# A change to a kernel

A Trainium2 kernel in raw Bass. Each change is traced through the code before it is run; then its result is given, and at the end why.

## The inputs

From the reference program:

~~~python
kernel_name = 'mk_gnn_resnorm_d4_gnn_r32_5db10b'
~~~

The reference program's inputs, by name, type and shape:

~~~text
x: float32 [50000, 64]
src: int32 [50000]
dst: int32 [50000]
edge_attr_2: float32 [50000, 2]
edge_attr_48: float32 [50000, 48]
edge_attr_64: float32 [50000, 64]
edge_weight: float32 [50000]
L0_gnn_W0_1: float32 [64, 64]
L0_gnn_W1_1: float32 [64, 64]
L0_gnn_b1: float32 [64]
L0_gnn_W0_2: float32 [64, 64]
L0_gnn_W1_2: float32 [64, 64]
L0_gnn_b2: float32 [64]
L1_gnn_W1: float32 [48, 64]
L1_gnn_b1: float32 [64]
L1_gnn_W2: float32 [64, 64]
L1_gnn_b2: float32 [64]
L1_gnn_W3: float32 [64, 64]
L1_gnn_b3: float32 [64]
L1_gnn_W4: float32 [64, 64]
L1_gnn_b4: float32 [64]
L2_gnn_W: float32 [64, 64]
L2_gnn_al: float32 [64, 1]
L2_gnn_ar: float32 [64, 1]
L3_gnn_Wq: float32 [3, 64, 64]
L3_gnn_bq: float32 [3, 64]
L3_gnn_Wk: float32 [3, 64, 64]
L3_gnn_bk: float32 [3, 64]
L3_gnn_Wv: float32 [3, 64, 64]
L3_gnn_bv: float32 [3, 64]
L3_gnn_We: float32 [3, 64, 2]
L3_gnn_Wskip: float32 [3, 64, 64]
L3_gnn_bskip: float32 [3, 64]
L3_gnn_gamma: float32 [3, 64]
L3_gnn_beta: float32 [3, 64]
~~~

## The kernel

This version passes the check below. Parts that the changes do not touch are left out, as marked.

~~~python
import concourse.bass as bass
from concourse import mybir
from contextlib import ExitStack, contextmanager
F32 = mybir.dt.float32
I32 = mybir.dt.int32
U32 = mybir.dt.uint32
BF16 = mybir.dt.bfloat16
ALU = mybir.AluOpType
ACT = mybir.ActivationFunctionType
AX = mybir.AxisListType
N = 50000
P = 125
T = N // P
D = 64
W = D + 1
H = 3
F3 = D + 3
# ... lines 18 to 35 left out
def ahead(eng, first, second, nb=NB):
# ... lines 37 to 71 left out
class Chain:
    def __init__(self, eng, sem, per, start=0):
        self.eng, self.sem, self.per, self.start = eng, sem, per, start
    def at(self, b):
# ... lines 76 to 82 left out
class Program:
# ... lines 84 to 87 left out
    def sem(self, ctx, name):
# ... lines 89 to 91 left out
        if nth == len(mine):
            mine.append(self.keep.enter_context(self.nc.semaphore(f"{name}{nth}")))
        return mine[nth]
    def pool_dma_sem(self, name):
        self.count += 1
        return self.keep.enter_context(self.nc.semaphore(f"{name}_{self.count}"))
# ... lines 98 to 108 left out
    def sb(self, ctx, name, shape, dt=F32):
        self.count += 1
        return ctx.enter_context(self.nc.sbuf_tensor(f"{name}_{self.count}", shape, dt))
    def ps(self, ctx, name, shape):
        self.count += 1
        return ctx.enter_context(self.nc.psum_tensor(f"{name}_{self.count}", shape, F32))
# ... lines 115 to 118 left out
def wide(ap, shape):
    return ap.to_broadcast(shape)
def setup(k, keep, span):
    nc, a, sb, sem = k.nc, k.a, k.sb, k.sem
# ... lines 123 to 135 left out
    k.ident = sb(keep, "ident", [P, P])
    k.ones = sb(keep, "ones", [P, P])
    x_all = sb(span, "x_all", [P, T, D])
    with k.stage() as ctx:
# ... lines 140 to 166 left out
        s_x, s_y, s_hv = sem(ctx, "s_x"), sem(ctx, "s_y"), sem(ctx, "s_hv")
# ... lines 168 to 172 left out
        with nc.Block() as block:
            @block.sync
            def _(sp):
# ... lines 176 to 185 left out
                for i in range(XN):
                    sp.wait_ge(s_y, i + 1)
# ... lines 188 to 196 left out
            def _(dve):
# ... lines 198 to 261 left out
                for i in range(XN):
                    q = slice(i * XT, (i + 1) * XT)
                    dve.tensor_tensor(x_all[:, q, :], x_all[:, q, :], wide(k.dinv[:, q].unsqueeze(2), [P, XT, D]), ALU.mult).then_inc(s_y, 1)
# ... lines 265 to 299 left out
class Edges:
# ... lines 301 to 321 left out
    def pool(self, pool, agg):
        k = self.k
        def gather(b, h, r):
# ... lines 325 to 327 left out
            for index, _, _, now in self.gathers:
                pool.tensor_copy(now[:, h, :], cols(index, b)).then_inc(self.s_index, 1)
# ... lines 330 to 406 left out
def filter_edges(k, table):
    nc, a, sb, sem, ps = k.nc, k.a, k.sb, k.sem, k.ps
    HC = HALF * P
    with k.stage() as ctx:
# ... lines 411 to 436 left out
        with nc.Block() as block:
# ... lines 438 to 456 left out
            def _(pe):
                pe.wait_ge(s_w, 8 * 16)
                pe.transpose(pT[0:D, 0, 0:D], w3[:, :], k.ident[0:D, 0:D]).then_inc(s_w34, 1)
# ... lines 460 to 498 left out
            def _(act):
                def body(b, h, r):
# ... lines 501 to 507 left out
                    act.activation(act_in[:, :, :], act_in[:, :, :], ACT.Exp, scale=0.5).then_inc(s_a, 1)
# ... lines 509 to 542 left out
def segment_softmax(k, logits, heads):
    nc, sb, sem = k.nc, k.sb, k.sem
    with k.stage() as ctx:
# ... lines 546 to 553 left out
        with nc.Block() as block:
            @block.vector
            def _(dve):
# ... lines 557 to 559 left out
                for i in range(heads):
# ... lines 561 to 573 left out
                    dve.tensor_tensor(one, one, full[:, :], ALU.subtract).then_inc(s_ready, 1)
# ... lines 575 to 587 left out
    nc, a, sb, sem = k.nc, k.a, k.sb, k.sem
# ... lines 589 to 658 left out
def transformer_logits(k, kept, logits, table):
    nc, a, sb, sem, ps = k.nc, k.a, k.sb, k.sem, k.ps
    HC = HALF * P
    with k.stage() as ctx:
# ... lines 663 to 673 left out
        s_w, s_fold, s_ea, s_v, s_kept, s_T, s_Ts, s_U, s_dot, s_c = (
            sem(ctx, n) for n in ("s_w", "s_fold", "s_ea", "s_v", "s_kept", "s_T", "s_Ts", "s_U", "s_dot", "s_c"))
        with nc.Block() as block:
# ... lines 677 to 700 left out
            def _(pe):
# ... lines 702 to 705 left out
                pe.wait_ge(s_c, 4)
# ... lines 707 to 728 left out
            def _(dve):
                dve.memset(kept[:, :, D + 2:D + 3], 1.0).then_inc(s_c, 1)
                dve.memset(farT[D:D + 1, :, :], 1.0).then_inc(s_c, 1)
                dve.wait_ge(s_ea, 16)
                dve.tensor_copy(kept[:, :, D:D + 2], ea[:, :].rearrange("p (t f) -> p t f", f=2)).then_inc(s_c, 1)
                dve.wait_ge(s_fold, 1)
                dve.tensor_copy(fold[:, :], pU[0:D + 1, 0, 0:W3]).then_inc(s_c, 1)
                dve.wait_ge(s_c, 4)
# ... lines 737 to 750 left out
S = 100
K = 128
TILES = N // S
# ... lines 754 to 760 left out
    sb = k.sb
# ... lines 762 to 773 left out
def windows(k):
    nc, a, sb, sem, ps = k.nc, k.a, k.sb, k.sem, k.ps
    GR = TILES // J
    with k.stage() as ctx:
# ... lines 778 to 808 left out
        at = lambda t, g: bass.IndirectOffsetOnAxis(ap=t[:, g:g + 1].bitcast(U32), axis=0)
        with nc.Block() as block:
            @block.gpsimd
            def _(pool):
# ... lines 813 to 815 left out
                for g in range(GR):
                    pool.indirect_dma_start(row_i[:, g, :], None, a["dst"].rearrange("(p t) -> p t", t=T), at(where_i, g)).then_inc(s_row, 16)
                pool.wait_ge(s_start, 1)
                one = lambda t: t.rearrange("(e o) -> e o", o=1)
                for g in range(GR):
                    for out, src in ((src_i, one(a["src"])), (dst_i, one(a["dst"])), (wgt, one(a["edge_weight"])), (attr, a["edge_attr_2"])):
                        pool.indirect_dma_start(out[:, g, :], None, src, at(start_i, g)).then_inc(s_win, 16)
# ... lines 823 to 829 left out
            def _(pe):
# ... lines 831 to 834 left out
                for g in range(GR):
                    for t in (srcf[:, g, :], dstf[:, g, :], wgt[:, g, :], attr[:, g, :].rearrange("j (e f) -> j f e", f=2)[:, 0, :],
# ... lines 837 to 839 left out
                        pe.transpose(pT[n % 2][:, 0:J], t, k.ident[:, :]).then_inc(s_t, 1)
                        n += 1
                for c in range(T // S):
                    pe.wait_ge(s_tc, n - 1)
                    pe.transpose(pT[n % 2][0:S, 0:P], k.dinv[:, c * S:(c + 1) * S], k.ident[:, :]).then_inc(s_t, 1)
# ... lines 845 to 849 left out
            def _(dve):
# ... lines 851 to 861 left out
                dve.tensor_scalar(diag[:, :], k.ident[:, :], dlast[:, 0:1], None, ALU.mult).then_inc(s_diag, 1)
# ... lines 863 to 904 left out
    def __init__(self, k, ctx, table, width=D):
# ... lines 906 to 925 left out
class Norm:
    def __init__(self, k, ctx, newton=False):
# ... lines 928 to 935 left out
    def first(self, dve, link, r, h):
# ... lines 937 to 958 left out
    def newton_steps(self, pool, h, nth, done):
# ... lines 960 to 966 left out
        for n, step in enumerate(steps):
# ... lines 968 to 970 left out
            pool.wait_ge(self.s_step, done * len(steps) + n + 1)
        pool.sem_inc(self.s_std, 1)
def window_cheb(k, xs, table, w0, w1, bias, outs, skip=None):
    nc, a, sb, sem, ps = k.nc, k.a, k.sb, k.sem, k.ps
    with k.stage() as ctx:
# ... lines 976 to 991 left out
        s_w, s_v, s_xT, s_xTs, s_aTs, s_hot, s_B, s_Bused, s_y, s_one, s_v2, s_leftused = (sem(ctx, n) for n in names)
        s_in = [sem(ctx, "s_in") for _ in range(2)]
        s_left = [sem(ctx, "s_left") for _ in range(2)]
        s_out = [sem(ctx, "s_out") for _ in range(2)]
        with nc.Block() as block:
            @block.sync
            def _(sp):
# ... lines 999 to 1005 left out
                def store(b, h, r):
                    sp.wait_ge(s_y, b + 1)
                    for t, o in zip(y, outs):
                        sp.dma_start(nodes(o, b), t[:, h, :, :]).then_inc(s_out[h], 16)
# ... lines 1010 to 1013 left out
                for h in range(2):
                    sp.wait_ge(s_out[h], 16 * len(outs) * WB // 2)
# ... lines 1016 to 1071 left out
            def _(dve):
# ... lines 1073 to 1082 left out
                def combine(b, h, r):
# ... lines 1084 to 1090 left out
                    if skip is None:
                        if started(r):
                            dve.wait_ge(s_out[h], r * (16 * len(outs)))
                        dve.tensor_scalar(y[0][:, h, :, :], z[:, h, :, :], 0.0, None, ALU.max)
                        c.link(dve.scalar_tensor_tensor(y[1][:, h, :, :], z[:, h, :, :], 0.0, dinv, ALU.max, ALU.mult))
                        dve.sem_inc(s_y, 1)
# ... lines 1097 to 1102 left out
                def finish(b, h, r):
                    c2.at(b)
                    if started(r):
                        dve.wait_ge(s_out[h], r * 16)
                    norm.second(dve, c2.link, z[:, h, :, :], h, y[0][:, h, :, :], b + 1)
                    dve.sem_inc(s_y, 1)
# ... lines 1109 to 1113 left out
def window_filter(k, x, out):
    nc, a, sb, sem, ps = k.nc, k.a, k.sb, k.sem, k.ps
# ... lines 1116 to 1118 left out
    with k.stage() as ctx:
# ... lines 1120 to 1152 left out
        (s_w, s_w34, s_fold, s_we, s_one, s_two, s_v, s_Z, s_E, s_H, s_G, s_soft, s_used, s_msg, s_hot,
         s_Gused, s_rstd, s_y, s_mv, s_out, s_tick, s_low, s_exp, s_ln) = (sem(ctx, n) for n in names)
# ... lines 1155 to 1158 left out
        with nc.Block() as block:
            @block.sync
            def _(sp):
# ... lines 1162 to 1186 left out
                sp.wait_ge(s_out, 16 * WB // 2)
# ... lines 1188 to 1197 left out
            def _(pe):
                pe.wait_ge(s_w, 8 * 16)
                pe.transpose(pZ[0:D, 0, 0:D], w3[:, :], k.ident[0:D, 0:D]).then_inc(s_w34, 1)
# ... lines 1201 to 1241 left out
            def _(act):
# ... lines 1243 to 1248 left out
                def finish(b, h, r):
                    if h == 1:
                        act.wait_ge(s_rstd, r + 1)
                        if started(r):
                            act.wait_ge(s_out, r * 16)
                        for u in range(2 * U):
                            ins = act.activation(y[:, u // U, u % U, :], z[:, u // U, u % U, :], ACT.Identity, bias=shift[:, u:u + 1], scale=rstd[:, u:u + 1])
                        ins.then_inc(s_y, 1)
                        act.wait_ge(s_y, r + 1)
                        act.dma_start(pair(r), y[:, :, :, :].rearrange("i h u d -> i (h u) d")).then_inc(s_out, 16)
                stagger(act, WB, (1, softplus), (-2, finish))
            @block.vector
            def _(dve):
# ... lines 1262 to 1299 left out
                def one_hots(b, h, r):
                    if started(r):
                        dve.wait_ge(s_G, b - 1)
                    dve.tensor_tensor(hot[:, h, :, :], wide(k.iota_s[:, :].unsqueeze(1), [K, U, S]),
                                      wide(k.w_rel[:, bass.ds(b * U, U)].unsqueeze(2), [K, U, S]), ALU.is_equal).then_inc(s_hot, 1)
                def combine(b, h, r):
# ... lines 1306 to 1309 left out
                    if started(r):
                        dve.wait_ge(s_y, r)
# ... lines 1312 to 1339 left out
def attention(k, x, out):
    nc, a, sb, sem, ps = k.nc, k.a, k.sb, k.sem, k.ps
    B = 10
    HB = B // 2
    NBATCH = TILES // B
    GT = 2 * B
    NG = TILES // GT
    RB, XB = 6, 6
    LB = 3
    STEPS = NBATCH + LB + 2
    with k.stage() as ctx:
# ... lines 1351 to 1367 left out
        relp = sb(ctx, "relp", [GT, NG, K])
        cont = sb(ctx, "cont", [GT, NG, K + 1])
        pen = sb(ctx, "pen", [GT, NG, K + 1])
# ... lines 1371 to 1378 left out
        names = ("s_w", "s_load", "s_pen", "s_oh", "s_al", "s_dot", "s_S", "s_T", "s_m", "s_exp", "s_sums", "s_P", "s_Ps", "s_hot", "s_msg", "s_A",
                 "s_aTs", "s_B", "s_Bused", "s_var", "s_rstd", "s_ln", "s_std", "s_y", "s_out", "s_v", "s_used")
        (s_w, s_relp, s_pen, s_hotT, s_er, s_E, s_logit, s_LT, s_shifted, s_exp, s_al, s_alT, s_alpha, s_hot, s_ra, s_A,
         s_aT, s_B, s_z, s_var, s_rstd, s_ln, s_scale, s_y, s_out, s_v, s_el) = (sem(ctx, n) for n in names)
# ... lines 1383 to 1386 left out
        with nc.Block() as block:
            @block.sync
            def _(sp):
# ... lines 1390 to 1404 left out
                sp.wait_ge(s_out, 16 * NG)
# ... lines 1406 to 1415 left out
            def _(pe):
# ... lines 1417 to 1430 left out
                def turn_alpha(g):
                    pe.wait_ge(s_al, g + 1)
                    pe.transpose(pL[:, K:K + GT], al[:, :], k.ident[0:GT, 0:GT]).then_inc(s_alT, 1)
# ... lines 1434 to 1450 left out
                for st in range(STEPS):
                    b = st - LB
# ... lines 1453 to 1462 left out
            def _(act):
                act.preload_act_table_set("natural_log_exp_and_others")
                def exps(g):
                    act.wait_ge(s_shifted, g + 1)
                    act.activation(ex[:, :], ex[:, :], ACT.Exp).then_inc(s_exp, 1)
# ... lines 1468 to 1478 left out
                def root(g):
# ... lines 1480 to 1482 left out
                    act.activation(rstd[:, g % 2, :], rstd[:, g % 2, :], ACT.Exp, scale=-0.5).then_inc(s_rstd, 1)
                def normalise(g):
                    act.wait_ge(s_scale, g + 1)
                    if g:
                        act.wait_ge(s_out, 16 * g)
                    for u in range(GT):
                        ins = act.activation(y[:, u, :], z[:, g % 2, u // B, u % B, :], ACT.Identity, bias=shift[:, g % 2, u:u + 1], scale=rstd[:, g % 2, u:u + 1])
                    ins.then_inc(s_y, 1)
                    act.wait_ge(s_y, g + 1)
                    act.dma_start(tiles(out, g * GT, GT), y[:, :, :]).then_inc(s_out, 16)
                for st in range(STEPS):
                    b = st - LB
                    if b >= 2 and b % 2 == 0:
                        root(b // 2 - 1)
                    if st % 2 == 0 and 2 <= st <= NBATCH:
                        exps(st // 2 - 1)
# ... lines 1499 to 1502 left out
                    if b >= 2 and b % 2 == 0:
                        normalise(b // 2 - 1)
            @block.vector
            def _(dve):
                v = Chain(dve, s_v, 0)
                v.at(0)
                link = v.link
                dve.wait_ge(s_w, 48)
                def node_terms(b):
# ... lines 1512 to 1514 left out
                    link(dve.tensor_tensor(eprod[:, b % 2, :, :], xg[:, b % XB, :, :], wide(war[:, :].unsqueeze(1), [S, B, D]), ALU.mult))
# ... lines 1516 to 1519 left out
                def one_hots(b):
                    if b >= 2:
                        dve.wait_ge(s_A, 2 * b - 2)
                    dve.tensor_tensor(hot[:, b % 2, :, :], wide(k.iota_s[:, :].unsqueeze(1), [K, B, S]),
                                      wide(k.w_rel[:, b * B:(b + 1) * B].unsqueeze(2), [K, B, S]), ALU.is_equal).then_inc(s_hot, 1)
                def edge_terms(b):
                    dve.wait_ge(s_rows[b % RB], 16 * B * (b // RB + 1))
                    link(dve.tensor_tensor(prod[:, b % 2, :, :], rows[:, b % RB, :, :], wide(wal[:, :].unsqueeze(1), [K, B, D]), ALU.mult))
# ... lines 1528 to 1535 left out
                def maxima(g):
# ... lines 1537 to 1540 left out
                    dve.tensor_tensor(ex[:, :], lt, full[:, :], ALU.subtract).then_inc(s_shifted, 1)
# ... lines 1542 to 1549 left out
                def weigh(b):
                    g = b // 2
                    dve.wait_ge(s_alpha, g + 1)
                    if b >= 2:
                        dve.wait_ge(s_A, 2 * b - 2)
                    dve.tensor_tensor(ra[:, b % 2, :, :], rows[:, b % RB, :, :], wide(alpha[:, g % 2, (b % 2) * B:(b % 2 + 1) * B].unsqueeze(2), [K, B, D]), ALU.mult).then_inc(s_ra, 1)
                def combine(b):
                    g = b // 2
                    dve.wait_ge(s_B, b + 1)
                    if g >= 2:
                        dve.wait_ge(s_y, g - 1)
# ... lines 1561 to 1589 left out
                for st in range(STEPS):
                    b = st - LB
                    if 1 <= b <= NBATCH:
                        combine(b - 1)
                    if 0 <= b < NBATCH:
                        weigh(b)
# ... lines 1596 to 1610 left out
def transformer(k, x, out):
    nc, a, sb, sem, ps = k.nc, k.a, k.sb, k.sem, k.ps
    HD = H * D
    Q = 4
    QUADS, PAIRS = TILES // Q, TILES // 2
    GT = 20
    GP, NG = GT // 2, TILES // GT
    UT = 10
# ... lines 1619 to 1627 stand in the diff
        xg = sb(ctx, "xg", [S, XG, GT, W])
        hotT = sb(ctx, "hotT", [S, 2, UT * K])
        hot = sb(ctx, "hot", [K, 2, UT, S])
        xd = sb(ctx, "xd", [K, 2, 2, W])
        prod = sb(ctx, "prod", [K, 2, 2, H, W])
        logits = sb(ctx, "logits", [K, 2, H, GT])
        alpha = sb(ctx, "alpha", [K, 2, H, GT])
        value = sb(ctx, "value", [K, VP, 2, HD])
# ... lines 1636 to 1638 left out
        cen = sb(ctx, "cen", [S, 2, GT, D])
        sq = sb(ctx, "sq", [S, 2, GT, D])
        mean, ssq, rstd, tmp = (sb(ctx, n, [S, 2, GT]) for n in ("mean", "ssq", "rstd", "tmp"))
        cont = sb(ctx, "cont", [H * GT, NG, K + 1])
        pen = sb(ctx, "pen", [H * GT, NG, K + 1])
        top, full, ex, run, al = (sb(ctx, n, [H * GT, K]) for n in ("top", "full", "ex", "run", "al"))
        wq = sb(ctx, "wq", [D, H, W])
        wk = sb(ctx, "wk", [D, H, F3])
# ... lines 1647 to 1652 stand in the diff
        relp = o[0:H * GT, :, :, :].rearrange("p a b c -> p (a b c)")[:, 0:NG * K].rearrange("p (g e) -> p g e", e=K)
        pR = ps(ctx, "pR", [F3, 512])
        pY = [ps(ctx, "pY", [K, 2, 512]) for _ in range(2)]
        pD = ps(ctx, "pD", [K, 512])
        pO = ps(ctx, "pO", [S, 512])
        pX = ps(ctx, "pX", [K, 512])
        names = ("s_w", "s_one", "s_fold", "s_c", "s_pen", "s_load", "s_attr", "s_R", "s_Rs", "s_oh", "s_hot", "s_dot", "s_U", "s_Z", "s_Vs", "s_ready", "s_S",
                 "s_T", "s_m", "s_exp", "s_al", "s_P", "s_Ps", "s_msg", "s_xT", "s_xTs", "s_O", "s_Oused", "s_v", "s_zc", "s_stack", "s_var", "s_rstd",
                 "s_std", "s_sums", "s_part", "s_leftused", "s_kept", "s_y", "s_out", "s_ln")
        (s_w, s_one, s_fold, s_c, s_pen, s_relp, s_attr, s_R, s_Rs, s_hotT, s_hot, s_D, s_Ds, s_Y, s_value, s_prod, s_L, s_LT, s_shift, s_exp, s_al, s_alT,
         s_alpha, s_vw, s_X, s_Xs, s_O, s_Os, s_v, s_cen, s_sq, s_var, s_rstd, s_norm, s_gam, s_next, s_oused, s_res, s_y, s_out, s_ln) = (sem(ctx, n) for n in names)
        s_rows = [k.pool_dma_sem("s_rows") for _ in range(RQ)]
        s_rel, s_xg = [sem(ctx, "s_rel") for _ in range(2)], [sem(ctx, n) for n in ("s_in", "s_in", "s_left", "s_left")]
        loads = [(late[D:W, i, :], a["L3_gnn_beta"][i, :].unsqueeze(0)) for i in range(H - 1)]
        loads.append((beta[:, :], a["L3_gnn_beta"][H - 1, :].partition_broadcast(S)))
        for i in range(H):
            loads += [(wq[:, i, 0:D], a["L3_gnn_Wq"][i, :, :]), (wq[:, i, D:W], a["L3_gnn_bq"][i, :].unsqueeze(1)),
                      (wk[:, i, 0:D], a["L3_gnn_Wk"][i, :, :]), (wk[:, i, D:D + 2], a["L3_gnn_We"][i, :, :]),
                      (wk[:, i, D + 2:F3], a["L3_gnn_bk"][i, :].unsqueeze(1)),
                      (nat[:, i, 0:D], a["L3_gnn_Wv"][i, :, :]), (nat[:, i, D:D + 2], a["L3_gnn_We"][i, :, :]),
                      (nat[:, i, D + 2:F3], a["L3_gnn_bv"][i, :].unsqueeze(1)),
# ... lines 1674 to 1692 stand in the diff
        def turned_x(st):
            return sum(n_x(i) is not None for i in range(st))
        with nc.Block() as block:
            @block.sync
            def _(sp):
                for t, w in loads:
                    sp.dma_start(t, w).then_inc(s_w, 16)
                for i in range(H):
# ... lines 1701 to 1707 left out
                def load_x(g):
                    if g >= XG:
                        sp.wait_ge(s_res, g - XG + 1)
# ... lines 1711 to 1714 left out
                for st in range(STEPS):
                    if st % GP == 7 and st // GP + 1 < NG:
                        load_x(st // GP + 1)
                    if st % UP == 1 and 1 <= st // UP < NU - 1:
                        load_rel(st // UP + 1)
                sp.wait_ge(s_out, 16 * NG)
            @block.gpsimd
            def _(pool):
# ... lines 1723 to 1731 left out
                def scale_and_add(g, i):
                    c, t = cen[:, g % 2, :, :], sq[:, g % 2, :, :]
                    n = norms.index((g, i)) + 1
                    pool.wait_ge(s_norm, n)
                    pool.tensor_tensor(c, c, wide(gamma[:, i, :].unsqueeze(1), [S, GT, D]), ALU.mult).then_inc(s_gam, 1)
                    pool.wait_ge(s_gam, scaled.index((g, i)) + 1)
                    if i < H - 1:
                        pool.tensor_tensor(t, c, o[:, g % 2, :, (i + 1) * D:(i + 2) * D], ALU.add).then_inc(s_next, 1)
                        if i == H - 2:
                            pool.wait_ge(s_next, scaled.index((g, i)) + 1)
                            pool.sem_inc(s_oused, 1)
                    else:
                        pool.tensor_tensor(c, c, wide(beta[:, :].unsqueeze(1), [S, GT, D]), ALU.add).then_inc(s_next, 1)
                for q in range(RQ):
                    gather(q)
# ... lines 1747 to 1753 stand in the diff
            def _(pe):
# ... lines 1755 to 1765 stand in the diff
                    if q:
                        pe.wait_ge(s_Rs, q)
                    for u in range(Q):
                        ins = pe.transpose(pR[:, u * K:(u + 1) * K], rows[:, q % RQ, u, :], k.ident128[:, :])
                    ins.then_inc(s_R, 1)
                def spread(p):
                    pe.wait_ge(s_hotT, p // UP + 1)
                    pe.wait_ge(s_xg[p // GP % XG], 16 * (p // GP // XG + 1))
                    if p:
                        pe.wait_ge(s_Ds, p)
                    for i in range(2):
                        t = 2 * p + i
                        ins = pe.matmul(pD[:, i * W:(i + 1) * W], hotT[:, p // UP % 2, t % UT * K:(t % UT + 1) * K], xg[:, p // GP % XG, t % GT, :], start=True, stop=True)
                    ins.then_inc(s_D, 1)
                def products(p):
# ... lines 1781 to 1783 left out
                    for i in range(2):
                        t = 2 * p + i
                        ins = pe.matmul(pY[p % 2][:, i, 0:Y3 + HD], rowsT[:, t // Q % 2, t % Q, :], wyv[:, :], start=True, stop=True)
                    ins.then_inc(s_Y, 1)
                def turn_x(q, st):
                    if q:
                        pe.wait_ge(s_Xs, q)
                    if st >= GP:
                        pe.wait_ge(s_shift, min(st // GP, NG))
                    if st >= GP + 2:
                        pe.wait_ge(s_alpha, min((st - 2) // GP, NG))
                    for u in range(Q):
                        t = q * Q + u
                        ins = pe.transpose(pX[0:W, u * S:(u + 1) * S], xg[:, t // GT % XG, t % GT, :], k.ident[0:S, 0:S])
                    ins.then_inc(s_X, 1)
                def sums(p):
# ... lines 1800 to 1802 left out
                    if p:
                        pe.wait_ge(s_Os, p)
                    for i in range(2):
                        t = 2 * p + i
                        pe.matmul(pO[:, i * HD:(i + 1) * HD], hot[:, p // UP % 2, t % UT, :], vw[:, p % 2, i, :], start=True, stop=False)
                        ins = pe.matmul(pO[:, i * HD:(i + 1) * HD], xT[:, t // Q % 2, t % Q, :], ws[:, :], start=False, stop=True)
                    ins.then_inc(s_O, 1)
                def turn_logits(g):
                    pe.wait_ge(s_L, (g + 1) * GP)
                    if g:
                        pe.wait_ge(s_alpha, g)
                    done = turned_x(g * GP + GP)
                    if done:
                        pe.wait_ge(s_Xs, done)
                    pe.transpose(pX[0:H * GT, 0:K], logits[:, g % 2, :, :].rearrange("e i u -> e (i u)"), k.ident128[:, :]).then_inc(s_LT, 1)
                def turn_alpha(g):
                    pe.wait_ge(s_al, g + 1)
                    pe.wait_ge(s_shift, g + 1)
                    done = turned_x(g * GP + GP + 2)
                    if done:
                        pe.wait_ge(s_Xs, done)
                    pe.transpose(pX[:, K:K + H * GT], al[:, :], k.ident[0:H * GT, 0:H * GT]).then_inc(s_alT, 1)
                turn_rows(0)
                for st in range(STEPS):
                    p = st - LB
                    if st % 2 == 0 and st // 2 + 1 < QUADS:
                        turn_rows(st // 2 + 1)
                    if st < PAIRS:
                        spread(st)
                    g, n = divmod(st, GP)
                    if n == 0 and 1 <= g <= NG:
                        turn_logits(g - 1)
                    if n == 2 and 1 <= g <= NG:
                        turn_alpha(g - 1)
                    if 0 <= p < PAIRS:
                        sums(p)
                    if st < PAIRS:
# ... lines 1840 to 1843 left out
            def _(act):
                act.preload_act_table_set("natural_log_exp_and_others")
                act.wait_ge(s_fold, 1)
                act.activation(wyv[:, 0:Y3], pY[0][0:F3, 0, 0:Y3], ACT.Copy)
                act.activation(wyv[:, Y3:Y3 + HD], pY[1][0:F3, 0, 0:HD], ACT.Copy).then_inc(s_c, 1)
# ... lines 1849 to 1858 left out
                def copy_value(p):
# ... lines 1860 to 1862 left out
                    act.activation(value[:, p % VP, :, :], pY[p % 2][:, :, Y3:Y3 + HD], ACT.Copy).then_inc(s_value, 1)
# ... lines 1864 to 1868 left out
                def copy_out(p):
                    act.wait_ge(s_O, p + 1)
                    g, t = p // GP, 2 * p % GT
                    if g >= 2:
                        act.wait_ge(s_oused, g - 1)
                    act.activation(o[:, g % 2, t:t + 2, :].rearrange("i u d -> i (u d)"), pO[:, 0:2 * HD], ACT.Copy).then_inc(s_Os, 1)
                def exps(g):
                    act.wait_ge(s_shift, g + 1)
                    act.activation(ex[:, :], ex[:, :], ACT.Exp, scale=float(D) ** -0.5).then_inc(s_exp, 1)
                def copy_alpha(g):
                    act.wait_ge(s_alT, g + 1)
                    if g >= 2:
# ... lines 1881 to 1889 stand in the diff
                    act.activation(rstd[:, g % 2, :], ssq[:, g % 2, :], ACT.Ln).then_inc(s_ln, 1)
                    act.wait_ge(s_ln, n)
                    act.activation(rstd[:, g % 2, :], rstd[:, g % 2, :], ACT.Exp, scale=-0.5).then_inc(s_rstd, 1)
                def store(g):
                    act.wait_ge(s_y, g + 1)
                    act.dma_start(tiles(out, g * GT, GT), cen[:, g % 2, :, :]).then_inc(s_out, 16)
                copy_rows(0)
                for st in range(STEPS):
                    p = st - LB
                    if st % 2 == 0 and st // 2 + 1 < QUADS:
                        copy_rows(st // 2 + 1)
                    if st < PAIRS:
                        copy_spread(st)
                    g, n = divmod(st, GP)
                    if n == 2 and 1 <= g <= NG:
# ... lines 1905 to 1924 stand in the diff
                dve.wait_ge(s_relp, 16 * H)
                dve.wait_ge(s_pen, 1)
                dve.tensor_tensor(cont[:, :, 1:K], relp[:, :, 1:K], relp[:, :, 0:K - 1], ALU.is_equal).then_inc(s_pen, 1)
                dve.wait_ge(s_pen, 2)
                dve.tensor_scalar(pen[:, :, :], cont[:, :, :], -1.0, BIG, ALU.add, ALU.mult).then_inc(s_pen, 1)
                dve.wait_ge(s_fold, 1)
                dve.wait_ge(s_w, 16 * len(loads))
                dve.tensor_copy(ws[:, :], pO[0:W, 0:HD]).then_inc(s_pen, 1)
                dve.wait_ge(s_pen, 4)
                dve.tensor_tensor(ws[D:W, D:HD], ws[D:W, D:HD], late[D:W, :, :].rearrange("o i d -> o (i d)"), ALU.add).then_inc(s_c, 1)
                v = Chain(dve, s_v, 0)
                v.at(0)
# ... lines 1937 to 1940 left out
                def one_hots(u):
                    if u >= 2:
                        dve.wait_ge(s_O, (u - 1) * UP)
                    dve.tensor_tensor(hot[:, u % 2, :, :], wide(k.iota_s[:, :].unsqueeze(1), [K, UT, S]),
                                      wide(k.w_rel[:, u * UT:(u + 1) * UT].unsqueeze(2), [K, UT, S]), ALU.is_equal).then_inc(s_hot, 1)
                def dots(p):
                    g, t = p // GP, 2 * p % GT
                    dve.wait_ge(s_value, p + 1)
                    dve.wait_ge(s_Ds, p + 1)
                    if g >= 2 and p % GP == 0:
                        dve.wait_ge(s_LT, g - 1)
                    if p >= 2:
                        dve.wait_ge(s_L, p - 1)
                    dve.tensor_tensor(prod[:, p % 2, :, :, :], pY[p % 2][:, :, 0:Y3].rearrange("e u (i d) -> e u i d", i=H),
                                      wide(xd[:, p % 2, :, :].unsqueeze(2), [K, 2, H, W]), ALU.mult).then_inc(s_prod, 1)
                    dve.wait_ge(s_prod, p + 1)
                    dve.tensor_reduce(logits[:, g % 2, :, t:t + 2].rearrange("e i u -> e u i"), prod[:, p % 2, :, :, :], AX.X, ALU.add).then_inc(s_L, 1)
                def maxima(g):
# ... lines 1959 to 1962 left out
                    dve.tensor_tensor(ex[:, :], lt, full[:, :], ALU.subtract).then_inc(s_shift, 1)
# ... lines 1964 to 1970 left out
                    dve.tensor_tensor(al[:, :], ex[:, :], top[:, :], ALU.mult).then_inc(s_al, 1)
                def weigh(p):
                    g, t = p // GP, 2 * p % GT
                    dve.wait_ge(s_alpha, g + 1)
                    dve.wait_ge(s_value, p + 1)
                    if p >= 2:
                        dve.wait_ge(s_O, p - 1)
                    for i in range(2):
# ... lines 1979 to 2005 stand in the diff
                    b = g % 2
                    v_, r, t = ssq[:, b, :], rstd[:, b, :], tmp[:, b, :]
                    dve.wait_ge(s_rstd, summed.index((g, i)) + 1)
                    link(dve.tensor_tensor(t, r, r, ALU.mult))
# ... lines 2010 to 2017 stand in the diff
                    if st % UP == 2 and st // UP + 1 < NU:
# ... lines 2019 to 2039 stand in the diff
    link(dve.tensor_scalar(mean, mean, 1.0 / D, None, ALU.mult))
    link(dve.tensor_tensor(r, r, wide(mean.unsqueeze(2), [P, G, D]), ALU.subtract))
    link(dve.tensor_tensor(tmp, r, r, ALU.mult))
    link(dve.tensor_reduce(var, tmp, AX.X, ALU.add))
    link(dve.tensor_scalar(var, var, 1.0 / D, eps, ALU.mult, ALU.add))
    dve.sem_inc(s_var, 1)
    dve.wait_ge(s_std, nth)
    link(dve.reciprocal(var, var))
    link(dve.tensor_tensor(out, r, wide(var.unsqueeze(2), [P, G, D]), ALU.mult))
def node_pass(k, kind, xs, agg_used, weights, bias, outs, skip=None):
    nc, a, sb, sem, ps = k.nc, k.a, k.sb, k.sem, k.ps
# ... lines 2051 to 2053 left out
    with k.stage() as ctx:
# ... lines 2055 to 2066 left out
        pO = ps(ctx, "pO", [P, G * D])
        s_w, s_v, s_f, s_T, s_Ts, s_O, s_var, s_std, s_y, s_stack, s_a = (
            sem(ctx, n) for n in ("s_w", "s_v", "s_f", "s_T", "s_Ts", "s_O", "s_var", "s_std", "s_y", "s_stack", "s_a"))
        s_in = [sem(ctx, "s_in") for _ in range(2)]
        s_out = [sem(ctx, "s_out") for _ in range(2)]
        n_in = 1 + (xs is not None) + (skip is not None)
        n_w = len(weights) + (bias is not None) + (kind == "filter")
        with nc.Block() as block:
            @block.sync
            def _(sp):
# ... lines 2077 to 2088 left out
                def store(b, h, r):
                    sp.wait_ge(s_y, b + 1)
                    for t, o in zip(y, outs):
                        sp.dma_start(rows(o[0], b, o[1]), t[:, h, :, :]).then_inc(s_out[h], 16)
                ahead(sp, load, store)
                for h in range(2):
                    sp.wait_ge(s_out[h], 16 * len(outs) * NB // 2)
            if product:
                @block.tensor
                def _(pe):
                    pe.wait_ge(s_w, 16 * n_w)
                    def transposes(b, h, r):
# ... lines 2101 to 2104 left out
                        for u in range(G):
                            ins = pe.transpose(pT[:, u // HALF, (u % HALF) * P:(u % HALF + 1) * P], stack[:, h, u, :], k.ident[:, :])
                        ins.then_inc(s_T, 1)
                    def products(b, h, r):
# ... lines 2109 to 2112 left out
                        for u in range(G):
                            last = bias is None
                            ins = pe.matmul(pO[:, u * D:(u + 1) * D], stackT[:, u // HALF, (u % HALF) * P:(u % HALF + 1) * P], w[:, :], start=True, stop=last)
                            if not last:
                                ins = pe.matmul(pO[:, u * D:(u + 1) * D], k.ones[0:1, :], brow[:, :], start=False, stop=True)
# ... lines 2118 to 2135 left out
            def _(dve):
                first = Chain(dve, s_f, {"attend": 3, "filter": 1}.get(kind, 1))
                c = Chain(dve, s_v, {"cheb1": 2, "cheb2": 9, "filter": 11, "attend": 9}[kind])
                dve.wait_ge(s_w, 16 * n_w)
                def stacking(b, h, r):
                    first.at(b)
                    dve.wait_ge(s_in[h], r * (16 * n_in) + 16 * n_in)
                    if kind == "filter":
                        first.link(dve.tensor_tensor(left[:, h, :, :], left[:, h, :, :], agg[:, h, :, 0:D], ALU.add))
                    elif kind == "attend":
                        den = stat[:, 2, :]
                        first.link(dve.tensor_scalar(den, agg[:, h, :, D], 1e-30, None, ALU.max))
                        first.link(dve.reciprocal(den, den))
                        first.link(dve.tensor_tensor(stack[:, h, :, :], agg[:, h, :, 0:D], wide(den.unsqueeze(2), [P, G, D]), ALU.mult))
                    else:
                        first.link(dve.scalar_tensor_tensor(stack[:, h, :, D:2 * D], agg[:, h, :, 0:D], -1.0, wide(cols(k.dinv, b).unsqueeze(2), [P, G, D]), ALU.mult, ALU.mult))
                    first.end()
                    dve.sem_inc(s_stack, 1)
                def rest(b, h, r):
                    c.at(b)
                    po = pO[:, :].rearrange("p (u d) -> p u d", d=D)
                    if product:
                        dve.wait_ge(s_O, b + 1)
                    if started(r):
                        dve.wait_ge(s_out[h], r * (16 * len(outs)))
                    if kind == "cheb1":
                        c.link(dve.tensor_scalar(y[0][:, h, :, :], po, 0.0, None, ALU.max))
                        dve.sem_inc(s_a, 1)
                        c.link(dve.tensor_tensor(y[1][:, h, :, :], y[0][:, h, :, :], wide(cols(k.dinv, b).unsqueeze(2), [P, G, D]), ALU.mult))
                    elif kind == "filter":
                        norm_steps(k, dve, c.link, left[:, h, :, :], tmp[:, :, :], stat, s_var, s_std, b + 1, y[0][:, h, :, :])
                        c.link(dve.tensor_tensor(tmp[:, :, :], y[0][:, h, :, :], wide(arow[:, :].unsqueeze(1), [P, G, D]), ALU.mult))
# ... lines 2168 to 2173 left out
                    dve.sem_inc(s_y, 1)
                    c.end()
                ahead(dve, stacking, rest)
def transformer_nodes(k, x, agg3, out):
    nc, a, sb, sem, ps = k.nc, k.a, k.sb, k.sem, k.ps
    HC = HALF * P
    with k.stage() as ctx:
        agg = sb(ctx, "agg", [P, 2, G, H, F3])
        xin = sb(ctx, "xin", [P, 2, G, W])
        aggT = sb(ctx, "aggT", [F3, H, P])
        aggT2 = sb(ctx, "aggT2", [F3, H, P])
        xT = sb(ctx, "xT", [W, P])
        xT2 = sb(ctx, "xT2", [W, P])
        nat = sb(ctx, "nat", [D, H, F3 + W])
        wv = sb(ctx, "wv", [F3, H, D])
# ... lines 2189 to 2197 left out
        pT = [ps(ctx, "pT", [F3, 512]) for _ in range(2)]
        pO = [ps(ctx, "pO", [P, 512]) for _ in range(2)]
        names = ("s_w", "s_wT", "s_wc", "s_v", "s_f", "s_T", "s_Ts", "s_O", "s_Oc", "s_var", "s_std", "s_y", "s_stack", "s_one", "s_part", "s_o3")
        s_w, s_wT, s_wc, s_v, s_f, s_T, s_Ts, s_O, s_Oc, s_var, s_std, s_y, s_stack, s_one, s_part, s_o3 = (sem(ctx, n) for n in names)
        s_in = [sem(ctx, "s_in") for _ in range(2)]
        s_out = [sem(ctx, "s_out") for _ in range(2)]
        aT, xTs = [aggT, aggT2], [xT, xT2]
        with nc.Block() as block:
            @block.sync
            def _(sp):
                for i in range(H):
                    for t, src in ((nat[:, i, 0:D], a["L3_gnn_Wv"][i, :, :]), (nat[:, i, D:D + 2], a["L3_gnn_We"][i, :, :]),
                                   (nat[:, i, D + 2:F3], a["L3_gnn_bv"][i, :].unsqueeze(1)),
                                   (nat[:, i, F3:F3 + D], a["L3_gnn_Wskip"][i, :, :]), (nat[:, i, F3 + D:F3 + W], a["L3_gnn_bskip"][i, :].unsqueeze(1)),
# ... lines 2212 to 2217 left out
                def store(b, h, r):
                    sp.wait_ge(s_y, b + 1)
                    sp.dma_start(rows(out, b, D), y[:, h, :, :]).then_inc(s_out[h], 16)
                ahead(sp, load, store)
                for h in range(2):
                    sp.wait_ge(s_out[h], 16 * NB // 2)
            @block.tensor
            def _(pe):
                pe.wait_ge(s_w, 16 * 7 * H)
                for i in range(H):
                    if i:
                        pe.wait_ge(s_wc, 2 * i)
                    pe.transpose(pT[0][0:F3, 0:D], nat[:, i, 0:F3], k.ident[0:D, 0:D])
                    pe.transpose(pT[1][0:W, 0:D], nat[:, i, F3:F3 + W], k.ident[0:D, 0:D]).then_inc(s_wT, 1)
                pe.wait_ge(s_wc, 2 * H)
                def body(b, h, r):
                    pe.wait_ge(s_stack, b + 1)
                    def turn(u):
# ... lines 2236 to 2239 left out
                        for j in range(H):
                            pe.transpose(pT[i][:, j * P:(j + 1) * P], agg[:, h, u, j, :], k.ident[:, :])
                        pe.transpose(pT[i][0:W, H * P:H * P + P], xin[:, h, u, :], k.ident[:, :]).then_inc(s_T, 1)
                    def product(u):
# ... lines 2244 to 2248 left out
                        pe.matmul(pO[i][:, 0:H * D], xTs[i][:, :], ws[:, :], start=True, stop=False, skip_group_check=True)
                        for j in range(H):
                            ins = pe.matmul(pO[i][:, j * D:(j + 1) * D], aT[i][:, j, :], wv[:, j, :], start=False, stop=True, skip_group_check=True)
# ... lines 2252 to 2259 left out
            def _(act):
                for i in range(H):
                    act.wait_ge(s_wT, i + 1)
                    act.activation(wv[:, i, :], pT[0][0:F3, 0:D], ACT.Copy).then_inc(s_wc, 1)
                    act.activation(ws[:, i * D:(i + 1) * D], pT[1][0:W, 0:D], ACT.Copy).then_inc(s_wc, 1)
                def body(b, h, r):
                    for u in range(G + 1):
# ... lines 2267 to 2275 left out
                        if u:
# ... lines 2277 to 2280 left out
                            act.activation(o3[:, u - 1, :], pO[i][:, 0:H * D], ACT.Copy).then_inc(s_Oc, 1)
# ... lines 2282 to 2286 left out
            def _(dve):
                first = Chain(dve, s_f, 3)
# ... lines 2289 to 2291 left out
                def stacking(b, h, r):
                    first.at(b)
                    dve.wait_ge(s_in[h], r * 32 + 32)
                    first.link(dve.tensor_scalar(den[:, :, :], agg[:, h, :, :, F3 - 1], 1e-30, None, ALU.max))
                    first.link(dve.reciprocal(den[:, :, :], den[:, :, :]))
                    first.link(dve.tensor_tensor(agg[:, h, :, :, :], agg[:, h, :, :, :], wide(den[:, :, :].unsqueeze(3), [P, G, H, F3]), ALU.mult))
                    first.end()
                    dve.sem_inc(s_stack, 1)
                def rest(b, h, r):
# ... lines 2301 to 2313 left out
                    if started(r):
                        dve.wait_ge(s_out[h], r * 16)
                    norm_steps(k, dve, c.link, s, tmp[:, :, :], stat, s_var, s_std, b * (H + 1) + H + 1, y[:, h, :, :])
                    dve.sem_inc(s_y, 1)
# ... lines 2318 to 2325 left out
        k.scaled = table("scaled", D)
# ... lines 2327 to 2384 left out
~~~

## The check

Each version is built for the chip and then run in the instruction-level simulator with its race detector on. The run must end, and the outputs must be finite and agree with the reference within bounds. A version can fail by a data race, a semaphore race, a deadlock, NaN or inf, wrong values, a read of memory that it has not written, or a refusal by the build. The simulator fills memory that was never written with NaN and refuses most reads of bytes that still belong to an earlier tile.

## Change 1, to the kernel above

~~~diff
--- before.py
+++ after.py
@@ -1619,9 +1619,9 @@
     UP, NU = UT // 2, TILES // UT
     RQ, VP, XG = 3, 16, 4
     LB = 14
-    CHAIN = LB + GP
+    CHAIN = LB + GP + 1
     Y3 = H * W
-    STEPS = PAIRS + LB + 20
+    STEPS = PAIRS + LB + 24
     with k.stage() as ctx:
         rows = sb(ctx, "rows", [K, RQ, Q, F3])
         rowsT = sb(ctx, "rowsT", [F3, 2, Q, K])
@@ -1647,6 +1647,7 @@
         nat = sb(ctx, "nat", [D, H, F3 + W])
         wyv = sb(ctx, "wyv", [F3, Y3 + HD])
         ws = sb(ctx, "ws", [W, HD])
+        centring = sb(ctx, "centring", [D, D])
         late = sb(ctx, "late", [W, H - 1, D])
         gamma = sb(ctx, "gamma", [S, H, D])
         beta = sb(ctx, "beta", [S, D])
@@ -1674,19 +1675,13 @@
                       (nat[:, i, F3:F3 + D], a["L3_gnn_Wskip"][i, :, :]), (nat[:, i, F3 + D:F3 + W], a["L3_gnn_bskip"][i, :].unsqueeze(1)),
                       (gamma[:, i, :], a["L3_gnn_gamma"][i, :].partition_broadcast(S))]
         tiles = lambda dram, t, n: dram.rearrange("(j i) d -> i j d", i=S)[:, t:t + n, 0:D]
-        def norm_at(st, first):
-            g, n = divmod(st - CHAIN - first, GP)
-            found = []
-            for back in range(2):
-                if 0 <= g - back < NG:
-                    i, rest = divmod(n + back * GP, 4)
-                    if rest == 0 and i < H + 1:
-                        found.append((g - back, i))
-            return found
-        centred = [x_ for st in range(STEPS) for x_ in norm_at(st, 0)]
-        summed = [x_ for st in range(STEPS) for x_ in norm_at(st, 1)]
-        norms = [x_ for st in range(STEPS) for x_ in norm_at(st, 2) if x_[1] < H]
-        scaled = [x_ for st in range(STEPS) for x_ in norm_at(st, 3) if x_[1] < H]
+        PIECES = {"mean": {1: 3, 2: 9, 3: 14}, "centre": {1: 4, 2: 10, 3: 16}, "square": {0: -1, 1: 4, 2: 10, 3: 16},
+                  "variance": {0: 0, 1: 6, 2: 11, 3: 17}, "scale": {0: 1, 1: 7, 2: 12, 3: 18}}
+        def due(what, st):
+            return [(g, i) for i, at in PIECES[what].items() for g, rest in [divmod(st - CHAIN - at, GP)] if rest == 0 and 0 <= g < NG]
+        centred, squared, summed, normed = ([x_ for st in range(STEPS) for x_ in due(what, st)] for what in ("centre", "square", "variance", "scale"))
+        norms = [x_ for x_ in normed if x_[1] < H]
+        scaled = norms
         def n_x(st):
             q, odd = divmod(st - LB + 1, 2)
             return q if not odd and 0 <= q < QUADS else None
@@ -1747,7 +1742,7 @@
                 for st in range(STEPS):
                     if st % 2 == 0 and st // 2 + RQ < QUADS:
                         gather(st // 2 + RQ)
-                    for g, i in norm_at(st, 3):
+                    for g, i in due("scale", st):
                         if i < H:
                             scale_and_add(g, i)
             @block.tensor
@@ -1755,11 +1750,16 @@
                 pe.wait_ge(s_w, 16 * len(loads))
                 for i in range(H):
                     pe.matmul(pY[0][0:F3, 0, i * W:(i + 1) * W], wk[:, i, :], wq[:, i, :], start=True, stop=True)
-                    pe.transpose(pY[1][0:F3, 0, i * D:(i + 1) * D], nat[:, i, 0:F3], k.ident[0:D, 0:D])
-                    ins = pe.transpose(pO[0:W, i * D:(i + 1) * D], nat[:, i, F3:F3 + W], k.ident[0:D, 0:D])
+                    if i:
+                        pe.transpose(pY[1][0:F3, 0, i * D:(i + 1) * D], nat[:, i, 0:F3], k.ident[0:D, 0:D])
+                        ins = pe.transpose(pO[0:W, i * D:(i + 1) * D], nat[:, i, F3:F3 + W], k.ident[0:D, 0:D])
+                    else:
+                        pe.wait_ge(s_c, 1)
+                        pe.matmul(pY[1][0:F3, 0, 0:D], nat[:, 0, 0:F3], centring[:, :], start=True, stop=True)
+                        pe.matmul(pO[0:W, 0:D], nat[:, 0, F3:F3 + W], centring[:, :], start=True, stop=True)
                 ins.then_inc(s_fold, 1)
                 pe.wait_ge(s_one, 2)
-                pe.wait_ge(s_c, 2)
+                pe.wait_ge(s_c, 3)
                 def turn_rows(q):
                     pe.wait_ge(s_rows[q % RQ], 16 * Q * (q // RQ + 1))
                     pe.wait_ge(s_attr, q + 1)
@@ -1881,9 +1881,15 @@
                         act.wait_ge(s_vw, (g - 1) * GP)
                     act.activation(alpha[:, g % 2, :, :].rearrange("e i u -> e (i u)"), pX[:, K:K + H * GT], ACT.Copy).then_inc(s_alpha, 1)
                 def square(g, i):
-                    n = centred.index((g, i)) + 1
-                    act.wait_ge(s_cen, n)
-                    act.activation(sq[:, g % 2, :, :], cen[:, g % 2, :, :], ACT.Square).then_inc(s_sq, 1)
+                    if i:
+                        act.wait_ge(s_cen, centred.index((g, i)) + 1)
+                        cur = cen[:, g % 2, :, :]
+                    else:
+                        act.wait_ge(s_Os, (g + 1) * GP)
+                        if g >= 2:
+                            act.wait_ge(s_y, g - 1)
+                        cur = o[:, g % 2, :, 0:D]
+                    act.activation(sq[:, g % 2, :, :], cur, ACT.Square).then_inc(s_sq, 1)
                 def root(g, i):
                     n = summed.index((g, i)) + 1
                     act.wait_ge(s_var, n)
@@ -1905,20 +1911,21 @@
                         copy_alpha(g - 1)
                     if 0 <= p < PAIRS:
                         copy_out(p)
+                    if n == 0 and 1 <= g <= NG:
+                        exps(g - 1)
                     if st < PAIRS:
                         copy_value(st)
                     if n_x(st) is not None:
                         copy_x(n_x(st))
-                    if n == 0 and 1 <= g <= NG:
-                        exps(g - 1)
-                    for c, i in norm_at(st, 0):
+                    for c, i in due("square", st):
                         square(c, i)
-                    for c, i in norm_at(st, 1):
+                    for c, i in due("variance", st):
                         root(c, i)
-                    if (st - CHAIN) % GP == 5 and 0 <= (st - CHAIN - 15) // GP < NG and st >= CHAIN + 15:
-                        store((st - CHAIN - 15) // GP)
+                    if (st - CHAIN) % GP == 9 and 0 <= (st - CHAIN - 19) // GP < NG:
+                        store((st - CHAIN - 19) // GP)
             @block.vector
             def _(dve):
+                dve.tensor_scalar(centring[:, :], k.ident[0:D, 0:D], 1.0 / D, None, ALU.subtract).then_inc(s_c, 1)
                 dve.memset(rows[:, :, :, D + 2:F3], 1.0).then_inc(s_one, 1)
                 dve.memset(xg[:, :, :, D:W], 1.0).then_inc(s_one, 1)
                 dve.memset(cont[:, :, :], 0.0).then_inc(s_pen, 1)
@@ -1979,27 +1986,21 @@
                         ins = dve.tensor_tensor(vw[:, p % 2, i, :].rearrange("e (i d) -> e i d", i=H), value[:, p % VP, i, :].rearrange("e (i d) -> e i d", i=H),
                                                 wide(alpha[:, g % 2, :, t + i].unsqueeze(2), [K, H, D]), ALU.mult)
                     ins.then_inc(s_vw, 1)
-                def centre(g, i):
+                def means(g, i):
                     b = g % 2
-                    if i == 0:
-                        dve.wait_ge(s_Os, (g + 1) * GP)
-                        if g >= 2:
-                            dve.wait_ge(s_out, 16 * (g - 1))
-                        cur = o[:, b, :, 0:D]
-                    else:
-                        cur = sq[:, b, :, :]
-                    if 0 < i < H:
-                        dve.wait_ge(s_next, scaled.index((g, i - 1)) + 1)
+                    cur = sq[:, b, :, :]
+                    dve.wait_ge(s_next, scaled.index((g, i - 1)) + 1)
                     if i == H:
-                        dve.wait_ge(s_next, scaled.index((g, i - 1)) + 1)
                         link(dve.scalar_tensor_tensor(cur, cen[:, b, :, :], 0.0, xg[:, g % XG, :, 0:D], ALU.max, ALU.add))
                         dve.sem_inc(s_res, 1)
                     link(dve.tensor_reduce(mean[:, b, :], cur, AX.X, ALU.add))
                     link(dve.tensor_scalar(mean[:, b, :], mean[:, b, :], 1.0 / D, None, ALU.mult))
-                    dve.tensor_tensor(cen[:, b, :, :], cur, wide(mean[:, b, :].unsqueeze(2), [S, GT, D]), ALU.subtract).then_inc(s_cen, 1)
+                def centre(g, i):
+                    b = g % 2
+                    dve.tensor_tensor(cen[:, b, :, :], sq[:, b, :, :], wide(mean[:, b, :].unsqueeze(2), [S, GT, D]), ALU.subtract).then_inc(s_cen, 1)
                 def variance(g, i):
                     b = g % 2
-                    dve.wait_ge(s_sq, centred.index((g, i)) + 1)
+                    dve.wait_ge(s_sq, squared.index((g, i)) + 1)
                     link(dve.tensor_reduce(ssq[:, b, :], sq[:, b, :, :], AX.X, ALU.add))
                     dve.tensor_scalar(ssq[:, b, :], ssq[:, b, :], 1.0 / D, EPS, ALU.mult, ALU.add).then_inc(s_var, 1)
                 def normalise(g, i):
@@ -2010,8 +2011,11 @@
                     link(dve.tensor_tensor(t, t, v_, ALU.mult))
                     link(dve.tensor_scalar(t, t, -0.5, 1.5, ALU.mult, ALU.add))
                     link(dve.tensor_tensor(r, r, t, ALU.mult))
+                    if i == 0 and g >= 2:
+                        dve.wait_ge(s_out, 16 * (g - 1))
+                    cur = cen[:, b, :, :] if i else o[:, b, :, 0:D]
                     done = s_norm if i < H else s_y
-                    dve.tensor_tensor(cen[:, b, :, :], cen[:, b, :, :], wide(r.unsqueeze(2), [S, GT, D]), ALU.mult).then_inc(done, 1)
+                    dve.tensor_tensor(cen[:, b, :, :], cur, wide(r.unsqueeze(2), [S, GT, D]), ALU.mult).then_inc(done, 1)
                 one_hots_T(0)
                 for st in range(STEPS):
                     p = st - LB
@@ -2019,21 +2023,23 @@
                         one_hots_T(st // UP + 1)
                     if st % UP == 3 and 0 <= (st - LB + 1) // UP + 1 < NU and st >= LB - UP - 1:
                         one_hots((st - LB + 1) // UP + 1)
-                    if 0 <= p + 1 < PAIRS:
-                        weigh(p + 1)
-                    if st < PAIRS:
-                        dots(st)
                     g, n = divmod(st, GP)
                     if n == 0 and 1 <= g <= NG:
                         maxima(g - 1)
-                    if n == 1 and 1 <= g <= NG:
+                    if 0 <= p + 1 < PAIRS:
+                        weigh(p + 1)
+                    for c, i in due("scale", st):
+                        normalise(c, i)
+                    if st < PAIRS:
+                        dots(st)
+                    if n == 0 and 1 <= g <= NG:
                         weights(g - 1)
-                    for c, i in norm_at(st, 0):
+                    for c, i in due("mean", st):
+                        means(c, i)
+                    for c, i in due("centre", st):
                         centre(c, i)
-                    for c, i in norm_at(st, 1):
+                    for c, i in due("variance", st):
                         variance(c, i)
-                    for c, i in norm_at(st, 2):
-                        normalise(c, i)
 def norm_steps(k, dve, link, r, tmp, stat, s_var, s_std, nth, out, eps=EPS):
     mean, var = stat[:, 0, :], stat[:, 1, :]
     link(dve.tensor_reduce(mean, r, AX.X, ALU.add))
~~~

### Trace

1. Hunks in order.
- Constants: `CHAIN = LB + GP + 1` = 14+10+1 = 25; `STEPS` = 250+14+24 = 288.
- New SBUF tile `centring` [64,64], 256 bytes per partition.
- `norm_at` becomes `PIECES`/`due`, with the lists centred, squared, summed, normed, norms and scaled.
- Pool loop uses `due("scale", st)`.
- PE preamble: for i = 0, two transposes become matmuls with `centring` into pY[1] and pO; `s_c` waits become 1 and 3.
- ACT `square`: i = 0 reads `o[..., 0:D]`, waiting on `s_Os` and `s_y`.
- ACT loop: `exps` moves ahead of `copy_value`; store moves.
- DVE: writes `centring`, incrementing `s_c`; `centre` splits into `means` and `centre` for i ≥ 1; `normalise` for i = 0 reads `o` and waits on `s_out`; loop order changes.

2. Preamble arithmetic. `centring` = I − 1/64. The matmul gives lhsT.T @ rhs, so `nat[:, 0, 0:F3]` [64,67] against [64,64] yields [67,64], each row with its mean over d removed. `nat[:, 0, F3:F3+W]` yields [65,64] likewise. These rows include the value bias and skip bias. Head 0 output is alpha-weighted value plus skip, both linear in these columns, so `o[..., 0:D]` is already centred. `late` is added only to `ws[D:W, D:HD]`, which leaves head 0 alone. Dropping mean and subtraction for i = 0 keeps the result.

3. Can `s_c >= 1` be met by another increment? ACT's and DVE's other printed increments follow `wait_ge(s_fold, 1)`, and `s_fold` comes from the PE's i = 2 transpose, after this wait. Only the `centring` write can meet it. It has no wait ahead of it on DVE, and `k.ident` comes from an earlier stage. Total is 1 (centring) + 1 (wyv) + 1 (ws) = 3, matching `wait_ge(s_c, 3)`.

4. PSUM in the preamble. The i = 0 matmuls have start and stop both true; later transposes go to columns 64 onward of the same banks. A cleared written-bit changes no data and nothing accumulates afterwards. fp32 operands, K = 64, output 64 columns: legal. Readers wait on `s_fold`.

5. Space. The larger tiles: xg 20800, value 24576, o 30720, cen and sq 20480, cont and pen 25800, hotT and hot 18240 bytes. With all visible ones the stage is roughly 170 KB per partition against about 208 KiB usable; 256 bytes more is small.

6. Schedule for group g, with B = 25+10g. Square at B−1, 4, 10, 16; variance at B+0, 6, 11, 17; scale at B+1, 7, 12, 18; means at B+3, 9, 14; centre at B+4, 10, 16; store at 44+10g = B+19. For g = 24: scale of i = 3 at 283, store at 284, both under 288. For st = 4 the store index is −4 and is rejected. All 25 groups run, as `sp.wait_ge(s_out, 16 * NG)` requires.

7. Do the counters agree with issue order? Each list enumerates `due(what, st)` over st, and each engine loops over the same call. `s_sq` follows `squared`, `s_cen` `centred`, `s_var`/`s_ln`/`s_rstd` `summed`, `s_norm`/`s_gam`/`s_next` `norms`. Sample, st = 35: centre(0,2), square(0,2), variance(1,0). Square(1,0) was issued at 34, so it precedes square(0,2) in both the list and the ACT queue. Each semaphore has one incrementing engine.

8. `square(g, 0)` reads `o` after `s_Os >= 10(g+1)`; the last copy_out, p = 10g+9, runs at st 10g+23 and the square at 10g+24, so the wait is reachable. It overwrites `sq[g%2]`, last read by variance(g−2, 3). `act.wait_ge(s_y, g - 1)` covers that, since the reduce is linked before the `s_y` increment; normalise(g−2,3) is at 10g+23. For g = 0, 1 the slot is fresh.

9. Removed block: the old centre(g,0) waited on `s_Os` and `s_out`. DVE now reads `o` in normalise(g,0), having waited on `s_sq` in variance and on `s_rstd`; ACT incremented these after its `s_Os` wait, so the write is ordered. `cen` is first written there, behind `dve.wait_ge(s_out, 16 * (g - 1))`. Could store(g−1) fill part of that count? It needs `s_y >= g`, from normalise(g−1,3) at 10g+33 on DVE, later than 10g+26. Only stores through g−2 can be in flight.

10. Reuse of `o`: copy_out of group g+2 begins at 10g+34 and waits for `s_oused >= g+1`, from pool (g,1) at 10g+32. Pool (g,0) waited on `s_norm`, so DVE's and ACT's reads of part 0 are before it. Reachable and ordered.

11. Split `means`/`centre`. `centre` has no wait of its own. For i = 1, 2 its `sq` input is the Pool's result, and DVE waited on `s_next` in `means` earlier in its queue. That also covers the Pool's read of `cen`, which centre overwrites. `mean[b]` is protected by the link in `means`. Chain's body is left out; yet variance reads `ssq` in an unlinked instruction right after a linked one, which needs an immediate wait. At st = B+4, means(g−1,3) uses the other slot of `mean` and `sq`. Square(g,i) then waits on `s_cen` before overwriting `sq`.

12. Tail reads without links: normalise(g,3) reads `rstd`, centre(g,3) reads `mean`. The next writers are group g+2. ACT's square(g+2,0) waits on `s_y`, so root follows; DVE had already waited on `s_sq` after centre(g,3). Both are ordered.

13. Deadlock around n = 0, st = 10g. DVE maxima needs PE turn_logits, which needs dots(10g−1), an earlier step. ACT exps needs maxima and now stands before copy_value(st). DVE dots(st) needs copy_value(st), but maxima is ahead of dots and weights behind it. Order resolves: turn_logits, maxima, exps, products, copy_value, dots, weights. ACT's copy_out before exps needs sums(p), whose weigh ran in the prior DVE step.

14. Does the later `s_res` starve xg? means(g,3) is at 39+10g, and load_x(g+4) feeds spread at 40+10g. It waits for `s_res >= g+1`. Nothing DVE does up to step 39+10g needs PE work of step 40+10g. SP issues load_rel(2(g+4)) before that load_x; load_rel(2(g+4)+1), queued behind it, serves one_hots_T at 42+10g. One step of margin, no cycle.

15. Pool progress. scale_and_add(g,0) at B+1 waits on normalise in the same step, whose variance and root are one step back. The gather issued at Pool step st is used by turn_rows at st+4, so Pool waiting within its step does not hold up PE.

16. pX sharing. turn_x waits on `s_shift` and `s_alpha`, turn_logits on `s_alpha` and `s_Xs`; those lines are unchanged. Moving maxima earlier keeps its read between `s_LT` and `s_shift`, so no bank overlap arises.

17. Weighing. No printed line leaves an access unordered or a wait unreachable. The riskiest new access is ACT's write of `sq` and read of `o` in square(g,0), closed by `act.wait_ge(s_Os, (g + 1) * GP)` and `act.wait_ge(s_y, g - 1)`. Residual risk sits in left-out lines and the one-step xg margin. The forecast is a pass.

Verdict before the run: it passes the check (chance of passing: 88 in 100).

### Result

The version passed the check.

## Why change 1 passed

A near version deadlocked:

~~~text
DeadlockException: Deadlock detected!
simulate(): machine quiescent with 5 timeline(s) still parked — deadlock:
  Core 0: SP waits for an instruction of its own.
  The program has branches, so an instruction said to be still to come may never run.
  Core 0: SP is stuck at I-36737 (UnconditionalBranch, just after kernel.py:1702): s_out0 (Sem148) is 384 and must be >= 400. SP I-37590 (DMACopy, kernel.py:2099) would add 16, but comes 86 instructions after this wait, on the same engine; 20 more instructions would add to it.
[cut]
~~~

From that version to this one:

~~~diff
--- before.py
+++ after.py
@@ -1622,5 +1622,5 @@
     CHAIN = LB + GP + 1
     Y3 = H * W
-    STEPS = PAIRS + LB + 20
+    STEPS = PAIRS + LB + 24
     with k.stage() as ctx:
         rows = sb(ctx, "rows", [K, RQ, Q, F3])
@@ -1888,5 +1888,4 @@
                         act.wait_ge(s_Os, (g + 1) * GP)
                         if g >= 2:
-                            act.wait_ge(s_res, g - 1)
                             act.wait_ge(s_y, g - 1)
                         cur = o[:, g % 2, :, 0:D]
~~~

The likeliest break was the loop's end. The change delays group g's store: `(st - CHAIN) % GP == 9` with `(st - CHAIN - 19) // GP` gives st = 25 + 10g + 19. For g = 24 that is st = 284. SP ends its block with `sp.wait_ge(s_out, 16 * NG)`, which is 400, so all 25 stores must be issued. The line that keeps this right is `STEPS = PAIRS + LB + 24`, which is 288: the loop reaches st = 287.

The near version has `STEPS = PAIRS + LB + 20` = 284, so its last st is 283. normalise(24, 3) still runs, at 25 + 240 + 18 = 283, but the store at 284 is never traced. Only 24 stores add 16 each, giving 384. The message shows exactly this: `s_out0` "is 384 and must be >= 400". The one further increment it locates comes after the wait on the same engine, so it cannot help; the message does not place the 20 others.

The other differing line, `act.wait_ge(s_res, g - 1)`, asks for nothing beyond `act.wait_ge(s_y, g - 1)`: DVE increments `s_res` in `means` before that group's `s_y` in `normalise`. That it is harmless alone follows from the code; not run.

The deciding rule, that a wait needs every increment it counts to be issued, is shown by code and message.

The trace in hindsight. The forecast was right. Step 6 decided it: with B = 25 + 10g it put the last scale at 283 and the last store at 284, both under 288, and tied them to the 400 that `sp.wait_ge(s_out, 16 * NG)` needs. The near version's 384 confirms that count from the other side. Step 5 took the shape of `o` from its uses, since its declaration is left out. Step 11 rested on the left-out body of Chain for what `link` waits for, and step 13 on the left-out waits of `products`. The pass settles both for the checker, together with step 14's one step of margin on `xg`; on a chip they are not run.

To carry over. When a change delays the last stage of a software pipeline, compute the step at which the final group's store falls and check it is below the loop bound, against the count the closing wait demands.
